# A change to a kernel

A Trainium2 kernel in Tile for eight cores. Each change is traced through the code before it is run; then its result is given, and at the end why.

## The inputs

From the reference program:

~~~python
kernel_name = 'mk_perceiver_d1_seqx_r2_7561ce'
~~~

The reference program's inputs, by name, type and shape, before any split over the cores:

~~~text
x: bfloat16 [2, 128, 512]
ctx_1024: bfloat16 [2, 2048, 512]
L0_xattn_Wq: bfloat16 [512, 512]
L0_xattn_bq: bfloat16 [512]
L0_xattn_Wk: bfloat16 [512, 512]
L0_xattn_bk: bfloat16 [512]
L0_xattn_Wv: bfloat16 [512, 512]
L0_xattn_bv: bfloat16 [512]
L0_xattn_Wo: bfloat16 [512, 512]
L0_xattn_bo: bfloat16 [512]
L0_attn_W_Q: bfloat16 [512, 512]
L0_attn_W_K: bfloat16 [512, 512]
L0_attn_W_V: bfloat16 [512, 512]
L0_ffn_W_r: bfloat16 [512, 512]
L0_ffn_W_k: bfloat16 [512, 512]
L0_ffn_W_v: bfloat16 [512, 512]
L0_ffn_mu_r: bfloat16 [512]
L0_ffn_mu_k: bfloat16 [512]
~~~

## The kernel

This version passes the check below.

~~~python
import numpy as np
import ml_dtypes
import concourse.bass as bass
import concourse.tile as tile
from concourse import mybir
ALU = mybir.AluOpType
ACT = mybir.ActivationFunctionType
AX = mybir.AxisListType
ET = mybir.EngineType
BF = mybir.dt.bfloat16
F32 = mybir.dt.float32
I32 = mybir.dt.int32
RG = [list(range(8))]
SCALE = float(1.0 / np.sqrt(32.0))
EPS = 1e-5
SAFE = 36.0
TW = ("L0_attn_W_Q", "L0_attn_W_K", "L0_attn_W_V", "L0_ffn_W_r", "L0_ffn_W_k", "L0_ffn_W_v")
VECS = ("L0_xattn_bq", "L0_xattn_bk", "L0_xattn_bv", "L0_xattn_bo", "L0_ffn_mu_r", "L0_ffn_mu_k")
def input_shard_spec():
    spec = {w: (("core_b", "hbm"), "core_a") for w in TW}
    spec["ctx_1024"] = ("core_a", ("core_b", "hbm"), None)
    return spec
def _const_tables():
    n = np.arange(128)
    ident = (n[:, None] == n[None, :]).astype(np.float32)
    b, j, p8 = n // 32, (n // 8) % 4, n % 8
    perm = (n[:, None] == (j * 32 + b * 8 + p8)[None, :]).astype(np.float32)
    negm = np.where(n[:, None] % 8 == n[None, :] % 8, 0.0, -30000.0).astype(np.float32)
    blk = (n[:, None] // 32 == np.arange(4)[None, :]).astype(np.float32)
    big = np.concatenate([ident, blk, perm, negm], axis=1).astype(ml_dtypes.bfloat16)
    hal = np.ones((8, 128, 1), np.float32)
    hal[0] = 0.0
    return big, hal
def kernel(tc, ins, outs):
    nc = tc.nc
    out = outs[0]
    big_np, hal_np = _const_tables()
    c_big = nc.inline_tensor(big_np, name="c_big")
    c_hal = nc.inline_tensor(hal_np, name="c_hal")
    with (
        tc.sbuf_pool(name="sb", bufs=1) as sb,
        tc.psum_pool(name="ps", bufs=1) as ps,
        tc.manual_schedule(),
    ):
        def two(tag, name):
            return ps.tile([128, 2, 512], F32, name=name, tag=tag)
        def one(tag, name, dt=F32):
            return ps.tile([128, 512] if dt == F32 else [128, 1024], dt, name=name, tag=tag)
        def tl(shape, name, dt=BF, **kw):
            return sb.tile(shape, dt, name=name, **kw)
        junk = tl([128, 512], "junk")
        nc.vector.memset(junk[:], 0.0)
        xall = tl([128, 2, 512], "xall")
        ctxT = tl([128, 4, 512], "ctxT")
        wq = tl([128, 4, 512], "wq")
        wk = tl([128, 4, 512], "wk")
        wv = tl([128, 4, 512], "wv")
        wo = tl([128, 4, 512], "wo")
        w6 = tl([128, 6, 2, 128], "w6")
        veca = tl([8, 128], "veca")
        vecb = tl([16, 128], "vecb")
        ib = tl([128, 132], "ib")
        pn = tl([128, 256], "pn")
        hal = tl([128, 1], "hal", F32)
        xo = tl([32, 512], "xo")
        def w4(name, lo, hi):
            return ins[name].rearrange("(k p) f -> p k f", p=128)[:, :, lo:hi]
        nc.scalar.dma_start_transpose(out=ctxT[:], in_=ins["ctx_1024"][0])
        nc.scalar.preload_act_table_set("natural_log_exp_and_others")
        nc.sync.dma_start(out=xall[:], in_=ins["x"].rearrange("b q f -> q b f"))
        nc.sync.dma_start(out=ib[:], in_=c_big[:, 0:132])
        nc.sync.dma_start(out=wk[:, :, 0:256], in_=w4("L0_xattn_Wk", 0, 256))
        nc.sync.dma_start(out=wq[:, :, 0:256], in_=w4("L0_xattn_Wq", 0, 256))
        def vec_load(i):
            dst = veca[4 * i : 4 * i + 4, :] if i < 2 else vecb[4 * i - 8 : 4 * i - 4, :]
            nc.gpsimd.dma_start(out=dst, in_=ins[VECS[i]].rearrange("(a f) -> a f", a=4))
        vec_load(0)
        vec_load(1)
        nc.gpsimd.dma_start(out=wk[:, :, 256:512], in_=w4("L0_xattn_Wk", 256, 512))
        nc.gpsimd.dma_start(out=wq[:, :, 256:512], in_=w4("L0_xattn_Wq", 256, 512))
        nc.gpsimd.dma_start(out=wv[:], in_=w4("L0_xattn_Wv", 0, 512))
        for i in range(2, 6):
            vec_load(i)
        for i, w in enumerate(TW):
            nc.sync.dma_start_transpose(out=w6[:, i], in_=ins[w][:, :])
        pid_sp = nc.sync.partition_id()
        nc.sync.dma_start(out=wo[:], in_=w4("L0_xattn_Wo", 0, 512))
        nc.sync.dma_start(out=pn[:], in_=c_big[:, 132:388])
        for a in range(2):
            nc.sync.dma_start(out=xo[16 * a : 16 * a + 16, :], in_=ins["x"][a, bass.ds(pid_sp * 16, 16), :])
        nc.sync.dma_start(out=hal[:], in_=c_hal[bass.ds(pid_sp, 1), :, :].rearrange("a p f -> p (a f)"))
        ident = ib[:, 0:128]
        blk = ib[:, 128:132]
        perm = pn[:, 0:128]
        negm = pn[:, 128:256]
        ones = tl([128, 128], "ones")
        onem = tl([128, 128], "onem")
        onec = tl([128, 1], "onec", F32)
        ism = tl([128, 32], "ism")
        nc.gpsimd.memset(ones[:], 1.0)
        nc.gpsimd.memset(onem[:], 1.0 / 512.0)
        nc.gpsimd.memset(onec[:], 1.0)
        epsc = tl([128, 1], "epsc", F32)
        nc.vector.memset(epsc[:], EPS)
        pid_v = nc.vector.partition_id()
        prev = (pid_v + 7) % 8
        av = pid_v // 4
        wt = tl([128, 8, 12, 128], "wt")
        rcv = tl([128, 8, 128], "rcv")
        hrc = tl([128, 8, 10], "hrc")
        fin = tl([64, 8, 256], "fin")
        with tc.collective(
            replica_groups=RG, shared_outs=[wt[:], rcv[:], hrc[:], fin[:]], sems=5
        ) as cc:
            s_w0, s_a, s_w1, s_h, s_f = cc.sems
            def wbcast(h):
                inc = cc.remote_dma_broadcast_einops(
                    wt[:, :, 6 * h : 6 * h + 6, :],
                    w6[:, 3 * h : 3 * h + 3].rearrange("p w k d -> p (w k) d"),
                    remote_sem=(s_w0, s_w1)[h],
                    repeat="R p w f -> S p R w f",
                )
                cc.wait_inc((s_w0, s_w1)[h], inc, acquire=[wt[:, :, 6 * h : 6 * h + 6, :]])
            t = one("B0", "warm")
            for i in range(10):
                nc.tensor.matmul(t[:], lhsT=junk[:, 0:128], rhs=junk[:], start=True, stop=True)
            xb = xall[:, bass.ds(av, 1), :].rearrange("p a f -> p (a f)")
            st = tl([128, 6], "st", F32)
            mv = tl([128, 2], "mv", F32)
            nc.vector.bn_stats(st[:], xb)
            nc.vector.bn_aggr(mv[:], st[:])
            lv = tl([128, 1], "lv", F32)
            rs = tl([128, 1], "rs", F32)
            nc.scalar.activation(lv[:], mv[:, 1:2], ACT.Ln, bias=epsc[:])
            nc.scalar.activation(rs[:], lv[:], ACT.Exp, scale=-0.5)
            xn = tl([128, 512], "xn")
            nc.vector.tensor_scalar(xn[:], xb, mv[:, 0:1], rs[:], ALU.subtract, ALU.mult)
            vcol = tl([128, 24], "vcol", F32)
            bqs = tl([128, 4], "bqs", F32)
            t = one("T", "pveca", BF)
            nc.tensor.transpose(t[:, 0:8], veca[:, :], ident[0:8, 0:8])
            nc.vector.tensor_copy(vcol[:, 0:8], t[:, 0:8])
            nc.vector.tensor_scalar(bqs[:], vcol[:, 0:4], SCALE, None, ALU.mult)
            bk, bo = vcol[:, 4:8], vcol[:, 12:16]
            kT = tl([128, 4, 512], "kT")
            qT = tl([128, 4, 128], "qT")
            qa = tl([128, 4, 128], "qa")
            xnT = tl([128, 4, 128], "xnT")
            kmx = tl([128, 4], "kmx", F32)
            kbl = tl([128, 4, 4], "kbl")
            viob = tl([128, 4], "viob")
            vjk = tl([128, 4, 4], "vjk")
            cnt = tl([128, 4], "cnt", F32)
            safe = tl([128, 4], "safe", F32)
            slot = [0]
            def nxt():
                slot[0] += 1
                return "B%d" % (slot[0] % 3)
            kt_ = {}
            qt_ = {}
            def kproj(m, lo=0, hi=4):
                if lo == 0:
                    kt_[m] = one(nxt(), "k%d" % m)
                for k in range(lo, hi):
                    nc.tensor.matmul(
                        kt_[m][:],
                        lhsT=wk[:, k, m * 128 : (m + 1) * 128],
                        rhs=ctxT[:, k, :],
                        start=(k == 0),
                        stop=(k == 3),
                    )
            def kevac(m):
                if m < 2:
                    nc.scalar.activation(kT[:, m], kt_[m][:], ACT.Identity, bias=bk[:, m : m + 1])
                else:
                    nc.vector.tensor_scalar(kT[:, m], kt_[m][:], bk[:, m : m + 1], None, ALU.add)
            def kmax(m):
                nc.vector.tensor_reduce(
                    kmx[:, m : m + 1], kT[:, m], axis=AX.X, op=ALU.max, apply_absolute_value=True
                )
            def kblk(m):
                nc.vector.tensor_scalar(kbl[:, m], blk, kmx[:, m : m + 1], None, ALU.mult)
            def qproj(m):
                qt_[m] = one(nxt(), "q%d" % m)
                for k in range(4):
                    nc.tensor.matmul(
                        qt_[m][:, 0:128],
                        lhsT=wq[:, k, m * 128 : (m + 1) * 128],
                        rhs=xnT[:, k, :],
                        start=(k == 0),
                        stop=(k == 3),
                    )
            def qevac(m):
                nc.vector.tensor_scalar(qT[:, m], qt_[m][:, 0:128], SCALE, bqs[:, m : m + 1], ALU.mult, ALU.add)
            def qabs(m):
                nc.vector.scalar_tensor_tensor(qa[:, m], qT[:, m], -1.0, qT[:, m], ALU.mult, ALU.max)
            tb = one("T", "bnd")
            def bound(g):
                nc.tensor.matmul(
                    tb[:, 16 * g : 16 * g + 4], lhsT=qa[:, g, :], rhs=kbl[:, g, :], start=True, stop=True
                )
            def viol(g):
                nc.vector.tensor_scalar(
                    vjk[:, g], tb[:, 16 * g : 16 * g + 4], SAFE, 0.0, ALU.is_gt, ALU.max, accum_out=viob[:, g : g + 1]
                )
            def gate(g):
                nc.tensor.matmul(
                    tb[:, 16 * g + 8 : 16 * g + 9], lhsT=ones[:], rhs=viob[:, g : g + 1], start=True, stop=True
                )
            def safeg(g):
                nc.vector.tensor_scalar(safe[:, g : g + 1], tb[:, 16 * g + 8 : 16 * g + 9], 0.5, None, ALU.is_lt)
            pts = [tl([128, 4, 4, 128], "pt%d" % g) for g in range(4)]
            def scores(g, i):
                t = two("P%d" % i, "st%d%d" % (g, i))
                for kt in range(4):
                    for j in (2 * i, 2 * i + 1):
                        nc.tensor.matmul(
                            t[:, j % 2, kt * 128 : (kt + 1) * 128],
                            lhsT=kT[32 * j : 32 * j + 32, g, kt * 128 : (kt + 1) * 128],
                            rhs=qT[32 * j : 32 * j + 32, g, :],
                            start=True,
                            stop=True,
                        )
                return t
            def expo(g, i, t):
                nc.scalar.activation(
                    pts[g][:, 2 * i : 2 * i + 2].rearrange("p j k q -> p j (k q)"),
                    t[:],
                    ACT.Exp,
                    scale=safe[:, g : g + 1],
                )
            v = tl([128, 4, 512], "v")
            def vproj(s):
                t = one(nxt(), "v%d" % s)
                for k in range(4):
                    nc.tensor.matmul(
                        t[:],
                        lhsT=ctxT[:, k, s * 128 : (s + 1) * 128],
                        rhs=wv[:, k, :],
                        start=(k == 0),
                        stop=(k == 3),
                    )
                nc.vector.tensor_copy(v[:, s], t[:])
            snd = tl([128, 8, 2, 4, 16], "snd")
            def pv(g):
                for z in range(2):
                    t = one(nxt(), "pv%d%d" % (g, z))
                    for kt in range(4):
                        for j in range(4):
                            nc.tensor.matmul(
                                t[32 * j : 32 * j + 32, 0:128],
                                lhsT=ones[:, 0:32] if z else v[:, kt, g * 128 + 32 * j : g * 128 + 32 * j + 32],
                                rhs=pts[g][:, j, kt, :],
                                start=(kt == 0),
                                stop=(kt == 3),
                            )
                    dst, src = snd[:, :, z, g, :], t[:, 0:128].rearrange("p (s q) -> p s q", s=8)
                    if g == 3 and z:
                        nc.scalar.copy(dst, src)
                    else:
                        nc.vector.tensor_copy(dst, src)
            t = one(nxt(), "pxt", BF)
            for k in range(4):
                nc.tensor.transpose(t[:, k * 128 : (k + 1) * 128], xn[:, k * 128 : (k + 1) * 128], ident)
            nc.scalar.copy(xnT[:].rearrange("p a b -> p (a b)"), t[:, 0:512])
            sc = {}
            kproj(0)
            kevac(0)
            qproj(0)
            qevac(0)
            kproj(1)
            kevac(1)
            kmax(0)
            qabs(0)
            kblk(0)
            sc[0] = scores(0, 0)
            sc[1] = scores(0, 1)
            qproj(1)
            qevac(1)
            bound(0)
            viol(0)
            qabs(1)
            kproj(2, 0, 2)
            gate(0)
            safeg(0)
            expo(0, 0, sc[0])
            expo(0, 1, sc[1])
            kmax(1)
            kblk(1)
            kproj(2, 2, 4)
            qproj(2)
            bound(1)
            viol(1)
            kevac(2)
            kproj(3, 0, 2)
            gate(1)
            safeg(1)
            kmax(2)
            qevac(2)
            qabs(2)
            kblk(2)
            kproj(3, 2, 4)
            sc[0] = scores(1, 0)
            expo(1, 0, sc[0])
            qproj(3)
            bound(2)
            viol(2)
            kevac(3)
            gate(2)
            safeg(2)
            sc[1] = scores(1, 1)
            expo(1, 1, sc[1])
            kmax(3)
            qevac(3)
            qabs(3)
            kblk(3)
            vproj(0)
            bound(3)
            viol(3)
            sc[0] = scores(2, 0)
            expo(2, 0, sc[0])
            gate(3)
            safeg(3)
            vproj(1)
            sc[1] = scores(2, 1)
            expo(2, 1, sc[1])
            t = one(nxt(), "pvecb", BF)
            nc.tensor.transpose(t[:, 0:16], vecb[:, :], ident[0:16, 0:16])
            nc.vector.tensor_copy(vcol[:, 8:24], t[:, 0:16])
            vproj(2)
            sc[0] = scores(3, 0)
            expo(3, 0, sc[0])
            vproj(3)
            sc[1] = scores(3, 1)
            expo(3, 1, sc[1])
            mur, muk = vcol[:, 16:20], vcol[:, 20:24]
            omr = tl([128, 4], "omr", F32)
            omk = tl([128, 4], "omk", F32)
            bvb = tl([128, 4], "bvb")
            hsnd = tl([128, 10], "hsnd")
            nc.vector.tensor_copy(bvb[:], vcol[:, 8:12])
            nc.vector.tensor_scalar(omk[:], muk, -1.0, 1.0, ALU.mult, ALU.add)
            nc.vector.tensor_scalar(omr[:], mur, -1.0, 1.0, ALU.mult, ALU.add)
            nc.vector.memset(hsnd[:, 9:10], 0.0)
            nc.vector.tensor_reduce(cnt[:, 0:1], safe[:], axis=AX.X, op=ALU.min)
            nc.vector.tensor_scalar(omk[:], omk[:], hal[:], None, ALU.mult)
            nc.vector.tensor_scalar(omr[:], omr[:], hal[:], None, ALU.mult)
            nc.vector.tensor_scalar(hsnd[:, 8:9], cnt[:, 0:1], 0.5, None, ALU.is_lt)
            for g in range(4):
                pv(g)
            wbcast(0)
            inc_a = cc.remote_dma_broadcast_einops(
                rcv[:],
                snd[:].rearrange("p s z g q -> p s (z g q)"),
                remote_sem=s_a,
                rearrange="R p S f -> S p R f",
            )
            cc.wait_inc(s_a, inc_a, acquire=[rcv[:]])
            wbcast(1)
            def wtl(w):
                return lambda k, m: wt[:, 4 * (k // 2) + m, 2 * w + k % 2, :]
            def mm44(dst, lhs, rhs, start, stop=True):
                for m in range(4):
                    for k in range(4):
                        nc.tensor.matmul(
                            dst[:, m * 32 : (m + 1) * 32],
                            lhsT=lhs(k, m),
                            rhs=rhs[:, k],
                            start=start and k == 0,
                            stop=stop and k == 3 and (start or m == 3),
                        )
            def woT(k, m):
                return wo[:, k, m * 128 : (m + 1) * 128]
            t = one("T", "pbv")
            for m in range(4):
                for k in range(4):
                    nc.tensor.matmul(
                        t[:, m : m + 1], lhsT=woT(k, m), rhs=bvb[:, k : k + 1], start=(k == 0), stop=(k == 3)
                    )
            bsum = tl([128, 4], "bsum", F32)
            nc.vector.tensor_tensor(bsum[:], t[:, 0:4], bo, ALU.add)
            t = one("B0", "pxo", BF)
            for k in range(4):
                nc.tensor.transpose(t[:, k * 32 : (k + 1) * 32], xo[:, k * 128 : (k + 1) * 128], ident[0:32, 0:32])
            xpb = tl([128, 4, 32], "xpb", F32)
            nc.vector.tensor_tensor(
                xpb[:],
                t[:, 0:128].rearrange("p (a b) -> p a b", a=4),
                bsum[:].unsqueeze(2).to_broadcast([128, 4, 32]),
                ALU.add,
            )
            xhi = tl([128, 128], "xhi")
            xlo = tl([128, 128], "xlo")
            xpf = xpb[:].rearrange("p a b -> p (a b)")
            nc.vector.tensor_copy(xhi[:], xpf)
            nc.vector.tensor_tensor(xlo[:], xpf, xhi[:], ALU.subtract)
            res_t = one("B1", "res")
            res = res_t[:, 0:128]
            nc.tensor.matmul(res, lhsT=ident, rhs=xhi[:], start=True, stop=False)
            nc.tensor.matmul(res, lhsT=ident, rhs=xlo[:], start=False, stop=False)
            res2_t = one("B2", "res2")
            res2 = res2_t[:, 0:128]
            nc.tensor.matmul(res2, lhsT=ident, rhs=xhi[:], start=True, stop=False)
            nc.tensor.matmul(res2, lhsT=ident, rhs=xlo[:], start=False, stop=False)
            def qkv(dst, lhs, cols):
                lo, hi = cols
                for k in range(4):
                    for j in range(4):
                        nc.tensor.matmul(
                            dst[32 * j : 32 * j + 32, lo * 128 : hi * 128],
                            lhsT=lhs(k),
                            rhs=wt[:, 4 * (k // 2) : 4 * (k // 2) + 4, :, 32 * j : 32 * j + 32].rearrange(
                                "p m (w kk) d -> p kk w m d", kk=2
                            )[:, k % 2, lo:hi],
                            start=(k == 0),
                            stop=(k == 3),
                        )
            wsum = tl([128, 384], "wsum", F32)
            t = two("P0", "pws")
            qkv(t[:, 0], lambda k: ones[:, 0:32], (0, 3))
            nc.scalar.copy(wsum[:], t[:, 0, 0:384])
            for j in range(4):
                nc.gpsimd.tensor_copy(ism[32 * j : 32 * j + 32, :], ident[32 * j : 32 * j + 32, 32 * j : 32 * j + 32])
            rv = rcv[:].rearrange("p (a i) f -> p a i f", a=2)
            z1 = tl([128, 2, 2, 64], "z1")
            nc.vector.tensor_tensor(z1[:], rv[:, :, 0:2, 64:128], rv[:, :, 2:4, 64:128], ALU.add)
            z2 = tl([128, 2, 64], "z2", F32)
            nc.vector.tensor_tensor(z2[:], z1[:, :, 0], z1[:, :, 1], ALU.add)
            lz = tl([128, 128], "lz", F32)
            rz = tl([128, 128], "rz", F32)
            nc.scalar.activation(lz[:], z2[:].rearrange("p a f -> p (a f)"), ACT.Ln)
            nc.scalar.activation(rz[:], lz[:], ACT.Exp, scale=-1.0)
            o1 = tl([128, 2, 2, 64], "o1")
            nc.vector.tensor_tensor(o1[:], rv[:, :, 0:2, 0:64], rv[:, :, 2:4, 0:64], ALU.add)
            o2 = tl([128, 2, 64], "o2", F32)
            nc.vector.tensor_tensor(o2[:], o1[:, :, 0], o1[:, :, 1], ALU.add)
            atb = tl([128, 4, 32], "atb")
            nc.vector.tensor_tensor(
                atb[:].rearrange("p g (a q) -> p a g q", a=2),
                o2[:].rearrange("p a (g q) -> p a g q", g=4),
                rz[:].rearrange("p (a g q) -> p a g q", a=2, g=4),
                ALU.mult,
            )
            mm44(res, woT, atb, False)
            x1b = tl([128, 4, 32], "x1b")
            nc.vector.tensor_copy(x1b[:].rearrange("p a b -> p (a b)"), res)
            tst = one("T", "pst")
            for c in (0, 1):
                for k in range(4):
                    for j in range(4):
                        nc.tensor.matmul(
                            tst[32 * j : 32 * j + 32, 0:1] if c == 0 else tst[32 * j : 32 * j + 32, 32:64],
                            lhsT=x1b[:, k, :],
                            rhs=onem[:, 0:1] if c == 0 else x1b[:, k, :],
                            start=(k == 0),
                            stop=(k == 3),
                        )
            xl = lambda k: x1b[:, k, :]
            tK = one("B0", "pK")
            tQ = two("P0", "pQ")
            tV = two("P1", "pV")
            qkv(tK, xl, (1, 2))
            qkv(tQ[:, 0], xl, (0, 1))
            qkv(tV[:, 0], xl, (2, 3))
            mm44(res2, woT, atb, False, False)
            nmean = tl([128, 1], "nmean", F32)
            nc.vector.tensor_scalar(nmean[:], tst[:, 0:1], -1.0, None, ALU.mult)
            gj = tl([128, 32], "gj", F32)
            esq = tl([128, 1], "esq", F32)
            nc.vector.scalar_tensor_tensor(
                gj[:], tst[:, 32:64], 1.0 / 512.0, ism[:], ALU.mult, ALU.mult, accum_out=esq[:]
            )
            var1 = tl([128, 1], "var1", F32)
            nc.vector.tensor_scalar(var1[:], tst[:, 0:1], nmean[:], esq[:], ALU.mult, ALU.add)
            lv1 = tl([128, 1], "lv1", F32)
            rs1 = tl([128, 1], "rs1", F32)
            nc.scalar.activation(lv1[:], var1[:], ACT.Ln, bias=epsc[:])
            nc.scalar.activation(rs1[:], lv1[:], ACT.Exp, scale=-0.5)
            kc = tl([128, 128], "kc", F32)
            krow = tl([128, 4, 32], "krow")
            nc.vector.scalar_tensor_tensor(
                kc[:], wsum[:, 128:256], nmean[:], tK[:, 128:256], ALU.mult, ALU.add
            )
            nc.vector.tensor_scalar(krow[:].rearrange("p a b -> p (a b)"), kc[:], rs1[:], None, ALU.mult)
            qc = tl([128, 4, 32], "qc", F32)
            nc.vector.scalar_tensor_tensor(
                qc[:].rearrange("p a b -> p (a b)"), wsum[:, 0:128], nmean[:], tQ[:, 0, 0:128], ALU.mult, ALU.add
            )
            qm = tl([128, 4], "qm", F32)
            nc.vector.tensor_reduce(qm[:], qc[:], axis=AX.X, op=ALU.max)
            qs = tl([128, 4, 32], "qs", F32)
            nc.vector.tensor_tensor(qs[:], qc[:], qm[:].unsqueeze(2).to_broadcast([128, 4, 32]), ALU.subtract)
            qe = tl([128, 4, 32], "qe", F32)
            nc.scalar.activation(qe[:], qs[:], ACT.Exp, scale=rs1[:])
            vrow = tl([128, 4, 32], "vrow")
            nc.vector.scalar_tensor_tensor(
                vrow[:].rearrange("p a b -> p (a b)"),
                wsum[:, 256:384],
                nmean[:],
                tV[:, 0, 256:384],
                ALU.mult,
                ALU.add,
            )
            tk = one("B0", "ptk")
            tvp = one("T", "ptv")
            for hq in range(4):
                for b in range(4):
                    nc.tensor.matmul(
                        tk[32 * b : 32 * b + 32, 32 * hq : 32 * hq + 32],
                        lhsT=krow[:, hq, :],
                        rhs=perm[:, 32 * b : 32 * b + 32],
                        start=True,
                        stop=True,
                    )
            tkv = tk[:, 0:128].rearrange("p (h q) -> p h q", q=8)
            km = tl([128, 8], "km", F32)
            nc.vector.tensor_reduce(km[:], tkv.rearrange("p h q -> p q h"), axis=AX.X, op=ALU.max)
            ks = tl([128, 16, 8], "ks", F32)
            nc.vector.tensor_tensor(ks[:], tkv, km[:].unsqueeze(1).to_broadcast([128, 16, 8]), ALU.subtract)
            ke = tl([128, 16, 8], "ke")
            nc.scalar.activation(ke[:], ks[:], ACT.Exp)
            qsum = tl([128, 4], "qsum", F32)
            nc.vector.tensor_reduce(qsum[:], qe[:], axis=AX.X, op=ALU.add)
            qr = tl([128, 4], "qr", F32)
            nc.vector.reciprocal(qr[:], qsum[:])
            qn = tl([128, 4, 32], "qn")
            nc.vector.scalar_tensor_tensor(
                qn[:], qe[:], rs1[:], qr[:].unsqueeze(2).to_broadcast([128, 4, 32]), ALU.mult, ALU.mult
            )
            for b in range(4):
                for hq in range(4):
                    nc.tensor.matmul(
                        tvp[32 * hq : 32 * hq + 32, 32 * b : 32 * b + 32],
                        lhsT=perm[:, 32 * b : 32 * b + 32],
                        rhs=vrow[:, hq, :],
                        start=True,
                        stop=True,
                    )
            vb = tl([128, 4, 32], "vb")
            nc.scalar.copy(vb[:].rearrange("p a b -> p (a b)"), tvp[:, 0:128])
            tq = one("B1", "ptq")
            for hq in range(4):
                for b in range(4):
                    nc.tensor.matmul(
                        tq[32 * b : 32 * b + 32, 32 * hq : 32 * hq + 32],
                        lhsT=qn[:, hq, :],
                        rhs=perm[:, 32 * b : 32 * b + 32],
                        start=True,
                        stop=True,
                    )
            ta = [two("P%d" % i, "pa%d" % i) for i in range(2)]
            for b in range(4):
                nc.tensor.matmul(ta[b // 2][:, b % 2, 0:128], lhsT=ident, rhs=negm, start=True, stop=False)
            ksum = tl([128, 8], "ksum", F32)
            nc.vector.tensor_reduce(ksum[:], ke[:].rearrange("p h q -> p q h"), axis=AX.X, op=ALU.add)
            kr = tl([128, 8], "kr", F32)
            nc.vector.reciprocal(kr[:], ksum[:])
            qb = tl([128, 16, 8], "qb")
            nc.vector.tensor_tensor(
                qb[:],
                tq[:, 0:128].rearrange("p (h q) -> p h q", q=8),
                kr[:].unsqueeze(1).to_broadcast([128, 16, 8]),
                ALU.mult,
            )
            kef = ke[:].rearrange("p h q -> p (h q)")
            qbf = qb[:].rearrange("p h q -> p (h q)")
            for b in range(4):
                nc.tensor.matmul(
                    ta[b // 2][:, b % 2, 0:128],
                    lhsT=kef[32 * b : 32 * b + 32, :],
                    rhs=qbf[32 * b : 32 * b + 32, :],
                    start=False,
                    stop=True,
                )
            am = tl([128, 4, 128], "am")
            nc.vector.tensor_scalar(am[:, 0:2], ta[0][:, :, 0:128], 0.0, None, ALU.max)
            nc.scalar.activation(am[:, 2:4], ta[1][:, :, 0:128], ACT.Relu)
            for b in range(4):
                for j in range(4):
                    nc.tensor.matmul(
                        res2[32 * j : 32 * j + 32, :].rearrange("p (h b q) -> p b h q", h=4, b=4)[:, b],
                        lhsT=vb[:, b, :],
                        rhs=am[:, b].rearrange("p (h j q) -> p j h q", h=4, j=4)[:, j],
                        start=False,
                        stop=(b == 3),
                    )
            x2b = tl([128, 4, 32], "x2b")
            sq2 = tl([128, 4, 32], "sq2")
            nc.vector.tensor_copy(x2b[:].rearrange("p a b -> p (a b)"), res2)
            nc.scalar.activation(sq2[:].rearrange("p a b -> p (a b)"), res2, ACT.Square)
            tl2 = one("B0", "pl2")
            for o, src in ((0, x2b), (1, sq2)):
                for k in range(4):
                    nc.tensor.matmul(
                        tl2[:, 32 * o : 32 * o + 32],
                        lhsT=onem[:],
                        rhs=src[:, k, :],
                        start=(k == 0),
                        stop=(k == 3),
                    )
            ty = one("B1", "pty")
            nc.tensor.matmul(ty[0:64, 0:256], lhsT=ident[:, 0:64], rhs=junk[:, 0:256], start=True, stop=False)
            x2p = tl([128, 2, 2, 16, 2], "x2p")
            nc.gpsimd.tensor_copy(
                x2p[:].rearrange("p l a q h -> p h l a q"),
                x2b[:].rearrange("p (h l) (a q) -> p h l a q", h=2, a=2),
            )
            def rows(src, stop):
                for l in range(2):
                    for a in range(2):
                        nc.tensor.matmul(
                            ty[32 * a : 32 * a + 32, l * 128 : l * 128 + 128],
                            lhsT=src[:, l, a].rearrange("p q h -> p (q h)"),
                            rhs=ident,
                            start=False,
                            stop=(stop and l == 1),
                        )
            msq = tl([128, 32], "msq", F32)
            nc.scalar.activation(msq[:], tl2[:, 0:32], ACT.Square)
            var2 = tl([128, 32], "var2", F32)
            nc.vector.tensor_tensor(var2[:], tl2[:, 32:64], msq[:], ALU.subtract)
            lv2 = tl([128, 32], "lv2", F32)
            rs2 = tl([128, 32], "rs2")
            nc.scalar.activation(lv2[:], var2[:], ACT.Ln, bias=epsc[:])
            nc.scalar.activation(rs2[:], lv2[:], ACT.Exp, scale=-0.5)
            xc = tl([128, 4, 32], "xc")
            nc.vector.tensor_tensor(
                xc[:], x2b[:], tl2[:, 0:32].unsqueeze(1).to_broadcast([128, 4, 32]), ALU.subtract
            )
            mixed = {}
            for nm_, mu in (("r", mur), ("k", muk)):
                a_ = tl([128, 4, 32], "a" + nm_)
                b_ = tl([128, 4, 32], "b" + nm_)
                nc.vector.tensor_tensor(a_[:], xc[:], mu.unsqueeze(2).to_broadcast([128, 4, 32]), ALU.mult)
                mixed[nm_] = (a_, b_)
            nc.vector.tensor_tensor(
                hsnd[:, 0:8].rearrange("p (k a) -> p k a", a=2),
                xc[:].rearrange("p k (a q) -> p k a q", a=2)[:, :, :, 15],
                rs2[:].rearrange("p (a q) -> p a q", a=2)[:, :, 15].unsqueeze(1).to_broadcast([128, 4, 2]),
                ALU.mult,
            )
            inc_h = cc.remote_dma_broadcast_einops(hrc[:], hsnd[:], remote_sem=s_h, repeat="R p f -> S p R f")
            cc.wait_inc(s_h, inc_h, acquire=[hrc[:]])
            rb = rs2[:].unsqueeze(1).to_broadcast([128, 4, 32])
            xa = {}
            xp = {}
            for nm_ in ("r", "k"):
                a_, b_ = mixed[nm_]
                xa[nm_] = tl([128, 4, 32], "xa" + nm_)
                nc.vector.tensor_tensor(xa[nm_][:], a_[:], rb, ALU.mult)
            xs = tl([128, 4, 32], "xs")
            nc.vector.tensor_tensor(xs[:], xc[:], rb, ALU.mult)
            for nm_ in ("r", "k"):
                xp[nm_] = tl([128, 4, 2, 16], "xp" + nm_)
                nc.vector.tensor_tensor(
                    xp[nm_][:, :, :, 1:16],
                    xs[:].rearrange("p k (a q) -> p k a q", a=2)[:, :, :, 0:15],
                    xa[nm_][:].rearrange("p k (a q) -> p k a q", a=2)[:, :, :, 0:15],
                    ALU.subtract,
                )
            tr = two("P0", "pfr")
            tkf = two("P1", "pfk")
            tf = {1: tr[:, 0], 0: tkf[:, 0]}
            for i in range(2):
                nc.tensor.matmul(tf[i][:, 0:128], lhsT=ident, rhs=junk[:, 0:128], start=True, stop=False)
            mm44(tf[1], wtl(3), xa["r"], False, False)
            mm44(tf[0], wtl(4), xa["k"], False, False)
            hv = hrc[:, bass.ds(prev, 1), 0:8].rearrange("p r (k a) -> p (r k) a", a=2)
            for nm_, om in (("r", omr), ("k", omk)):
                nc.vector.tensor_tensor(
                    xp[nm_][:, :, :, 0], hv, om[:].unsqueeze(2).to_broadcast([128, 4, 2]), ALU.mult
                )
            def mm44b(dst, w, src):
                for m in range(4):
                    for k in range(4):
                        nc.tensor.matmul(
                            dst[:, m * 32 : (m + 1) * 32],
                            lhsT=wtl(w)(k, m),
                            rhs=src[:, k].rearrange("p a q -> p (a q)"),
                            start=False,
                            stop=(k == 3 and m == 3),
                        )
            mm44b(tf[1], 3, xp["r"])
            mm44b(tf[0], 4, xp["k"])
            eh = tl([128, 128], "eh", F32)
            nc.vector.tensor_scalar(eh[:], tf[1][:, 0:128], -43.0, None, ALU.max)
            krl = tl([128, 128], "krl")
            nc.scalar.activation(krl[:], tf[0][:, 0:128], ACT.Relu)
            ka = tl([128, 4, 32], "ka")
            nc.vector.tensor_tensor(ka[:].rearrange("p a b -> p (a b)"), krl[:], krl[:], ALU.mult)
            e1 = tl([128, 128], "e1", F32)
            e2 = tl([128, 128], "e2", F32)
            rg = tl([128, 128], "rg", F32)
            nc.scalar.activation(e1[:], eh[:], ACT.Exp, scale=-1.0)
            nc.scalar.activation(e2[:], e1[:], ACT.Ln, bias=onec[:])
            nc.scalar.activation(rg[:], e2[:], ACT.Exp, scale=-1.0)
            tv = one("T", "pfv")
            mm44(tv, wtl(5), ka, True)
            rows(x2p, False)
            yb = tl([128, 2, 2, 16, 2], "yb")
            nc.vector.tensor_tensor(
                yb[:].rearrange("p l a q h -> p h l a q"),
                tv[:, 0:128].rearrange("p (h l a q) -> p h l a q", h=2, l=2, a=2),
                rg[:].rearrange("p (h l a q) -> p h l a q", h=2, l=2, a=2),
                ALU.mult,
            )
            rows(yb, True)
            yo = tl([64, 256], "yo")
            nc.vector.tensor_copy(yo[:], ty[0:64, 0:256])
            inc_f = cc.remote_dma_broadcast_einops(fin[:], yo[:], remote_sem=s_f, repeat="R p f -> S p R f")
            cc.wait_inc(s_f, inc_f, acquire=[fin[:]])
        for a in range(2):
            (nc.sync, nc.scalar)[a].dma_start(
                out=out[a].rearrange("(r q) (h f) -> (q h) r f", q=16, h=2),
                in_=fin[32 * a : 32 * a + 32],
            )
~~~

## The check

Each version is built for the chip and then run in the instruction-level simulator with its race detector on. The run must end, and the outputs must be finite and agree with the reference within bounds. A version can fail by a data race, a semaphore race, a deadlock, NaN or inf, wrong values, a read of memory that it has not written, or a refusal by the build. The simulator fills memory that was never written with NaN and refuses most reads of bytes that still belong to an earlier tile. Tile gives a tile its slot at its first write; tiles of one tag take their slots in the order in which the code first writes them, while other ready work may be reordered; a deadlock over slots is found when the kernel is built.

## Change 1, to the kernel above

~~~diff
--- before.py
+++ after.py
@@ -193,6 +193,9 @@
             def qevac(m):
                 nc.vector.tensor_scalar(qT[:, m], qt_[m][:, 0:128], SCALE, bqs[:, m : m + 1], ALU.mult, ALU.add)
             def qabs(m):
+                if m < 2:
+                    nc.scalar.activation(qa[:, m], qT[:, m], ACT.Abs)
+                    return
                 nc.vector.scalar_tensor_tensor(qa[:, m], qT[:, m], -1.0, qT[:, m], ALU.mult, ALU.max)
             tb = one("T", "bnd")
             def bound(g):
@@ -230,109 +233,125 @@
                     scale=safe[:, g : g + 1],
                 )
             v = tl([128, 4, 512], "v")
-            def vproj(s):
-                t = one(nxt(), "v%d" % s)
-                for k in range(4):
-                    nc.tensor.matmul(
-                        t[:],
+            vt_ = {}
+            def vproj(s, lo=0, hi=4):
+                if lo == 0:
+                    vt_[s] = one(nxt(), "v%d" % s)
+                for k in range(lo, hi):
+                    nc.tensor.matmul(
+                        vt_[s][:],
                         lhsT=ctxT[:, k, s * 128 : (s + 1) * 128],
                         rhs=wv[:, k, :],
                         start=(k == 0),
                         stop=(k == 3),
                     )
-                nc.vector.tensor_copy(v[:, s], t[:])
+            def vevac(s):
+                nc.vector.tensor_copy(v[:, s], vt_[s][:])
             snd = tl([128, 8, 2, 4, 16], "snd")
-            def pv(g):
-                for z in range(2):
-                    t = one(nxt(), "pv%d%d" % (g, z))
-                    for kt in range(4):
-                        for j in range(4):
-                            nc.tensor.matmul(
-                                t[32 * j : 32 * j + 32, 0:128],
-                                lhsT=ones[:, 0:32] if z else v[:, kt, g * 128 + 32 * j : g * 128 + 32 * j + 32],
-                                rhs=pts[g][:, j, kt, :],
-                                start=(kt == 0),
-                                stop=(kt == 3),
-                            )
-                    dst, src = snd[:, :, z, g, :], t[:, 0:128].rearrange("p (s q) -> p s q", s=8)
-                    if g == 3 and z:
-                        nc.scalar.copy(dst, src)
-                    else:
-                        nc.vector.tensor_copy(dst, src)
+            def pv(g, z, eng):
+                t = one(nxt(), "pv%d%d" % (g, z))
+                for kt in range(4):
+                    for j in range(4):
+                        nc.tensor.matmul(
+                            t[32 * j : 32 * j + 32, 0:128],
+                            lhsT=ones[:, 0:32] if z else v[:, kt, g * 128 + 32 * j : g * 128 + 32 * j + 32],
+                            rhs=pts[g][:, j, kt, :],
+                            start=(kt == 0),
+                            stop=(kt == 3),
+                        )
+                dst, src = snd[:, :, z, g, :], t[:, 0:128].rearrange("p (s q) -> p s q", s=8)
+                if eng == "a":
+                    nc.scalar.copy(dst, src)
+                else:
+                    nc.vector.tensor_copy(dst, src)
             t = one(nxt(), "pxt", BF)
             for k in range(4):
                 nc.tensor.transpose(t[:, k * 128 : (k + 1) * 128], xn[:, k * 128 : (k + 1) * 128], ident)
             nc.scalar.copy(xnT[:].rearrange("p a b -> p (a b)"), t[:, 0:512])
             sc = {}
+            def sc_exp(g, i):
+                expo(g, i, scores(g, i))
             kproj(0)
             kevac(0)
             qproj(0)
             qevac(0)
+            qabs(0)
             kproj(1)
             kevac(1)
             kmax(0)
-            qabs(0)
+            qproj(1)
+            qevac(1)
+            qabs(1)
             kblk(0)
             sc[0] = scores(0, 0)
             sc[1] = scores(0, 1)
-            qproj(1)
-            qevac(1)
             bound(0)
             viol(0)
-            qabs(1)
             kproj(2, 0, 2)
             gate(0)
             safeg(0)
             expo(0, 0, sc[0])
             expo(0, 1, sc[1])
+            kproj(2, 2, 4)
             kmax(1)
             kblk(1)
-            kproj(2, 2, 4)
             qproj(2)
+            kproj(3, 0, 2)
             bound(1)
+            kevac(2)
             viol(1)
-            kevac(2)
-            kproj(3, 0, 2)
+            qevac(2)
+            kproj(3, 2, 4)
+            sc[0] = scores(1, 0)
             gate(1)
             safeg(1)
+            expo(1, 0, sc[0])
+            qproj(3)
             kmax(2)
-            qevac(2)
             qabs(2)
             kblk(2)
-            kproj(3, 2, 4)
-            sc[0] = scores(1, 0)
-            expo(1, 0, sc[0])
-            qproj(3)
+            sc_exp(1, 1)
+            vproj(0, 0, 2)
             bound(2)
+            kevac(3)
             viol(2)
-            kevac(3)
+            qevac(3)
+            vproj(0, 2, 4)
+            sc[0] = scores(2, 0)
             gate(2)
             safeg(2)
-            sc[1] = scores(1, 1)
-            expo(1, 1, sc[1])
+            expo(2, 0, sc[0])
             kmax(3)
-            qevac(3)
             qabs(3)
             kblk(3)
-            vproj(0)
+            vproj(1, 0, 2)
+            sc_exp(2, 1)
+            vproj(1, 2, 4)
             bound(3)
+            vevac(0)
             viol(3)
-            sc[0] = scores(2, 0)
-            expo(2, 0, sc[0])
+            vproj(2, 0, 2)
+            sc[0] = scores(3, 0)
             gate(3)
             safeg(3)
-            vproj(1)
-            sc[1] = scores(2, 1)
-            expo(2, 1, sc[1])
-            t = one(nxt(), "pvecb", BF)
+            expo(3, 0, sc[0])
+            vevac(1)
+            vproj(2, 2, 4)
+            vevac(2)
+            sc_exp(3, 1)
+            vproj(3)
+            vevac(3)
+            pv(0, 1, "v")
+            pv(1, 1, "v")
+            pv(2, 1, "v")
+            pv(0, 0, "v")
+            pv(1, 0, "v")
+            pv(2, 0, "v")
+            pv(3, 1, "a")
+            pv(3, 0, "v")
+            t = one("T", "pvecb", BF)
             nc.tensor.transpose(t[:, 0:16], vecb[:, :], ident[0:16, 0:16])
             nc.vector.tensor_copy(vcol[:, 8:24], t[:, 0:16])
-            vproj(2)
-            sc[0] = scores(3, 0)
-            expo(3, 0, sc[0])
-            vproj(3)
-            sc[1] = scores(3, 1)
-            expo(3, 1, sc[1])
             mur, muk = vcol[:, 16:20], vcol[:, 20:24]
             omr = tl([128, 4], "omr", F32)
             omk = tl([128, 4], "omk", F32)
@@ -346,8 +365,6 @@
             nc.vector.tensor_scalar(omk[:], omk[:], hal[:], None, ALU.mult)
             nc.vector.tensor_scalar(omr[:], omr[:], hal[:], None, ALU.mult)
             nc.vector.tensor_scalar(hsnd[:, 8:9], cnt[:, 0:1], 0.5, None, ALU.is_lt)
-            for g in range(4):
-                pv(g)
             wbcast(0)
             inc_a = cc.remote_dma_broadcast_einops(
                 rcv[:],
@@ -371,37 +388,6 @@
                         )
             def woT(k, m):
                 return wo[:, k, m * 128 : (m + 1) * 128]
-            t = one("T", "pbv")
-            for m in range(4):
-                for k in range(4):
-                    nc.tensor.matmul(
-                        t[:, m : m + 1], lhsT=woT(k, m), rhs=bvb[:, k : k + 1], start=(k == 0), stop=(k == 3)
-                    )
-            bsum = tl([128, 4], "bsum", F32)
-            nc.vector.tensor_tensor(bsum[:], t[:, 0:4], bo, ALU.add)
-            t = one("B0", "pxo", BF)
-            for k in range(4):
-                nc.tensor.transpose(t[:, k * 32 : (k + 1) * 32], xo[:, k * 128 : (k + 1) * 128], ident[0:32, 0:32])
-            xpb = tl([128, 4, 32], "xpb", F32)
-            nc.vector.tensor_tensor(
-                xpb[:],
-                t[:, 0:128].rearrange("p (a b) -> p a b", a=4),
-                bsum[:].unsqueeze(2).to_broadcast([128, 4, 32]),
-                ALU.add,
-            )
-            xhi = tl([128, 128], "xhi")
-            xlo = tl([128, 128], "xlo")
-            xpf = xpb[:].rearrange("p a b -> p (a b)")
-            nc.vector.tensor_copy(xhi[:], xpf)
-            nc.vector.tensor_tensor(xlo[:], xpf, xhi[:], ALU.subtract)
-            res_t = one("B1", "res")
-            res = res_t[:, 0:128]
-            nc.tensor.matmul(res, lhsT=ident, rhs=xhi[:], start=True, stop=False)
-            nc.tensor.matmul(res, lhsT=ident, rhs=xlo[:], start=False, stop=False)
-            res2_t = one("B2", "res2")
-            res2 = res2_t[:, 0:128]
-            nc.tensor.matmul(res2, lhsT=ident, rhs=xhi[:], start=True, stop=False)
-            nc.tensor.matmul(res2, lhsT=ident, rhs=xlo[:], start=False, stop=False)
             def qkv(dst, lhs, cols):
                 lo, hi = cols
                 for k in range(4):
@@ -419,6 +405,37 @@
             t = two("P0", "pws")
             qkv(t[:, 0], lambda k: ones[:, 0:32], (0, 3))
             nc.scalar.copy(wsum[:], t[:, 0, 0:384])
+            t = one("T", "pbv")
+            for m in range(4):
+                for k in range(4):
+                    nc.tensor.matmul(
+                        t[:, m : m + 1], lhsT=woT(k, m), rhs=bvb[:, k : k + 1], start=(k == 0), stop=(k == 3)
+                    )
+            bsum = tl([128, 4], "bsum", F32)
+            nc.vector.tensor_tensor(bsum[:], t[:, 0:4], bo, ALU.add)
+            t = one("B0", "pxo", BF)
+            for k in range(4):
+                nc.tensor.transpose(t[:, k * 32 : (k + 1) * 32], xo[:, k * 128 : (k + 1) * 128], ident[0:32, 0:32])
+            xpb = tl([128, 4, 32], "xpb", F32)
+            nc.vector.tensor_tensor(
+                xpb[:],
+                t[:, 0:128].rearrange("p (a b) -> p a b", a=4),
+                bsum[:].unsqueeze(2).to_broadcast([128, 4, 32]),
+                ALU.add,
+            )
+            xhi = tl([128, 128], "xhi")
+            xlo = tl([128, 128], "xlo")
+            xpf = xpb[:].rearrange("p a b -> p (a b)")
+            nc.vector.tensor_copy(xhi[:], xpf)
+            nc.vector.tensor_tensor(xlo[:], xpf, xhi[:], ALU.subtract)
+            res_t = one("B1", "res")
+            res = res_t[:, 0:128]
+            nc.tensor.matmul(res, lhsT=ident, rhs=xhi[:], start=True, stop=False)
+            nc.tensor.matmul(res, lhsT=ident, rhs=xlo[:], start=False, stop=False)
+            res2_t = one("B2", "res2")
+            res2 = res2_t[:, 0:128]
+            nc.tensor.matmul(res2, lhsT=ident, rhs=xhi[:], start=True, stop=False)
+            nc.tensor.matmul(res2, lhsT=ident, rhs=xlo[:], start=False, stop=False)
             for j in range(4):
                 nc.gpsimd.tensor_copy(ism[32 * j : 32 * j + 32, :], ident[32 * j : 32 * j + 32, 32 * j : 32 * j + 32])
             rv = rcv[:].rearrange("p (a i) f -> p a i f", a=2)
@@ -462,7 +479,6 @@
             qkv(tK, xl, (1, 2))
             qkv(tQ[:, 0], xl, (0, 1))
             qkv(tV[:, 0], xl, (2, 3))
-            mm44(res2, woT, atb, False, False)
             nmean = tl([128, 1], "nmean", F32)
             nc.vector.tensor_scalar(nmean[:], tst[:, 0:1], -1.0, None, ALU.mult)
             gj = tl([128, 32], "gj", F32)
@@ -512,6 +528,7 @@
                         start=True,
                         stop=True,
                     )
+            mm44(res2, woT, atb, False, False)
             tkv = tk[:, 0:128].rearrange("p (h q) -> p h q", q=8)
             km = tl([128, 8], "km", F32)
             nc.vector.tensor_reduce(km[:], tkv.rearrange("p h q -> p q h"), axis=AX.X, op=ALU.max)
~~~

### Trace

1. Hunks in order.
 - `qabs`: m < 2 goes to ACT as `ACT.Abs`, `qT[:, m]` to `qa[:, m]`.
 - `vproj` takes `lo`/`hi` with tiles kept in `vt_`, and `vevac` is split off. `pv(g, z, eng)` now does one plane per call.
 - The attention sequence is reordered. `pvecb` moves from a `nxt()` slot to tag T and comes after all `pv` calls. Tags B0–B2, P0, P1, T.
 - The old `pv` loop before `wbcast(0)` is removed.
 - `pbv`, `pxo`, `res`, `res2` (T, B0, B1, B2) move behind `pws` (P0).
 - `mm44(res2, woT, atb, False, False)` moves from after `qkv(tV...)` to after the `tk` matmuls.

2. `ACT.Abs`. The operands are bf16 SBUF tiles, legal for ScalarE. Is a table switch or a missing function possible? The Trainium skill's page on activation LUTs says that cheap functions, abs among them, are in every set, so `natural_log_exp_and_others` serves. The value equals max(-q, q), which the DVE form computes. Writer of the source: `qevac(0)` and `qevac(1)` stand before `qabs(0)` and `qabs(1)` in the new order. Closed.

3. Slots of `nxt()`, numbered by call: pxt 1 B1, k0 2 B2, q0 3 B0, k1 4 B1, q1 5 B2, k2 6 B0, q2 7 B1, k3 8 B2, q3 9 B0, v0 10 B1, v1 11 B2, v2 12 B0, v3 13 B1. The `pv` calls take 14 to 21: B2, B0, B1, B2, B0, B1, B2, B0.

4. Does any first write come before the code line that frees its slot? Under `tc.manual_schedule()` that could be a cycle.
 - First trips: k1 in B1 follows the `xnT` copy of pxt. q1 in B2 follows `kevac(0)`. k2 in B0 follows `qevac(0)`.
 - Middle: q2 in B1 follows `kevac(1)`. k3 in B2, now `kproj(3, 0, 2)` ahead of `bound(1)`, follows `qevac(1)`, which was itself moved up. q3 in B0 follows `kevac(2)`. v0 in B1 follows `qevac(2)`. v1 in B2 follows `kevac(3)`. v2 in B0 follows `qevac(3)`.
 - Last: v3 in B1 follows `vevac(0)`. pv(0,1) in B2 follows `vevac(1)`, pv(1,1) in B0 follows `vevac(2)`, pv(2,1) in B1 follows `vevac(3)`. The five later `pv` calls each follow a copy three calls earlier.
 Every release stands earlier in the code than its taker.

5. P0 and P1. scores(1,0) comes after `expo(0, 0, sc[0])`; scores(1,1), inside `sc_exp(1, 1)`, after `expo(0, 1, sc[1])`. scores(2,0) follows expo(1,0), scores(2,1) follows `sc_exp(1, 1)`, scores(3,0) follows expo(2,0), scores(3,1) follows `sc_exp(2, 1)`. Placing scores(1,0) before `gate(1)` makes only its exponential wait for `safeg(1)`; `gate(1)` itself needs `viol(1)`, written earlier. No wait points forward in the code, so the engines' program orders cannot form a cycle here.

6. The bound chain. bound(g) needs `qa[:, g]` and `kbl[:, g]`. For g=0: qabs(0), kmax(0), kblk(0) all precede. g=1: kmax(1), kblk(1) precede `bound(1)`, and kevac(1) came long before. g=2: kevac(2), then kmax(2), qabs(2), kblk(2), then bound(2). g=3: kevac(3), qevac(3), kmax(3), qabs(3), kblk(3), then bound(3). Does a start flag in bank T fall between a write and its read? The order stays bound(g), viol(g), gate(g), safeg(g), and every T matmul is a complete single-matmul group, so nothing partial is lost.

7. Split accumulations. `kproj(3, 0, 2)` leaves B2 open while `bound(1)` writes T; it is closed by `kproj(3, 2, 4)`, with `kevac(3)` later still. `vproj(0, 0, 2)` leaves B1 open across bound(2) in T; `vproj(1, 0, 2)` leaves B2 open across scores(2,1) in P1; `vproj(2, 0, 2)` leaves B0 open across scores(3,0) in P0 and gate(3) in T. The PSUM page says that a first-matmul clear covers only its own 2 KiB bank, so none of these loses bits. The `kt_` and `vt_` dictionaries hold the tile between halves, and `lo == 0` creates it once. k=0 alone carries start.

8. Are all planes of `snd` written before the broadcast? The calls are (0,1), (1,1), (2,1), (0,0), (1,0), (2,0), (3,1), (3,0): eight distinct pairs. The z=0 calls read `v`, whose four `vevac` calls precede; each `pts[g]` has both exponentials earlier. Tile orders the ACT copy of (3,1) and the DVE copies against the send through `snd`.

9. `pvecb` on T: the earlier T tile `bnd` is last read by `safeg(3)`, earlier in the code. `vcol[:, 8:24]` is read first by `bvb` and `omk`, just below its copy; `mur`/`muk` are views only. No earlier line reads those columns. Next T tiles: pbv, pst, ptv, pfv, each after the preceding reader.

10. `pws` ahead of the `res` blocks. PE now waits for `wt` sooner. Could a core's send hang on the delayed work? `wbcast(0)`, the `snd` broadcast and `wbcast(1)` stand before it and need only w6 and `snd`; nothing in pbv or res feeds them. P0 was read last by expo(3,0). `pxo` takes B0 after the copy of pv(3,0), `res` takes B1 after pv(2,0), `res2` takes B2 after pv(3,1). The definitions of `woT`, `bvb` and `bo` remain above.

11. Moved `mm44` on `res2`. B2 is opened by xhi and xlo with stop False; between that and the moved call PE writes B1, T, B0, P0, P1 only. The `am` matmuls into `res2` and its copy come later. `atb` is unchanged in the meantime, and the sum loses no term. PE order to `tvp` in T is not disturbed.

12. Tile count is unchanged: three B banks, T, two 2-bank P tags, eight banks. No SBUF tile is added, and the collective's five semaphores keep their uses.

13. The riskiest new access is `kproj(3, 0, 2)` taking B2 ahead of `bound(1)`; the earlier `qevac(1)` closes it. No fault remains, so the forecast is a pass, with leftover doubt on builder behaviour for `ACT.Abs`.

Verdict before the run: it passes the check (chance of passing: 90 in 100).

### Result

The version passed the check.

## Why change 1 passed

A near version read memory that it had not written, or went out of bounds:

~~~text
concourse.bass_interp.WorkerFailure: Worker process crashed during simulation: 1 (exit code 1), 2 (exit code 1), 3 (exit code 1), 4 (exit code 1), 5 (exit code 1), 6 (exit code 1), 7 (exit code 1), 8 (exit code 1)
Worker 1 raised RuntimeError: Attempt to read data for sbuf tensor safe_199 (id: 45) accessed memory that's uninitialized
(The other workers' errors are in this exception's `raised`, and on stderr.)
~~~

From that version to this one:

~~~diff
--- before.py
+++ after.py
@@ -303,7 +303,8 @@
             qevac(2)
             kproj(3, 2, 4)
-            sc_exp(1, 0)
+            sc[0] = scores(1, 0)
             gate(1)
             safeg(1)
+            expo(1, 0, sc[0])
             qproj(3)
             kmax(2)
@@ -317,7 +318,8 @@
             qevac(3)
             vproj(0, 2, 4)
-            sc_exp(2, 0)
+            sc[0] = scores(2, 0)
             gate(2)
             safeg(2)
+            expo(2, 0, sc[0])
             kmax(3)
             qabs(3)
@@ -330,7 +332,8 @@
             viol(3)
             vproj(2, 0, 2)
-            sc_exp(3, 0)
+            sc[0] = scores(3, 0)
             gate(3)
             safeg(3)
+            expo(3, 0, sc[0])
             vevac(1)
             vproj(2, 2, 4)
~~~

The place most easily broken is the read of `safe[:, g : g + 1]` as the exponential's scale. The change issues `scores(1, 0)`, `scores(2, 0)` and `scores(3, 0)` ahead of `gate(g)` and `safeg(g)`, and `safeg` is the only writer of that column.

What keeps it right is that the exponential is split off: `expo(1, 0, sc[0])` stands after `safeg(1)`, and likewise for groups 2 and 3. The remaining `sc_exp(1, 1)`, `sc_exp(2, 1)` and `sc_exp(3, 1)` also come after their `safeg`.

The near version wrote `sc_exp(1, 0)`, `sc_exp(2, 0)` and `sc_exp(3, 0)` before `gate` and `safeg`. The read was then traced before its write, so no dependency on the later `safeg` could make it wait. Its message names `safe_199` as uninitialized; the first such read is likely `expo(1, 0)`, since `expo(0, ...)` follows `safeg(0)` in both versions.

The deciding rule, from the code and that message: of the writes to the bytes it reads, in straight code, Tile makes a read depend only on those that stand before it in the code. The slots also hold: every first write of a B, P or T tile follows, in code order, the last read of the tile it replaces.

The trace in hindsight. The forecast was right. Step 5 comes nearest to the deciding point: it says that placing scores(1,0) early "makes only its exponential wait for `safeg(1)`". That holds because the exponential is written after `safeg(1)`, a condition the step does not state or check for groups 2 and 3. Step 13 names the B2 slot of k3 as the riskiest access; that slot is safe, but the near version shows the sharper edge was `safe`. The recounted slots of step 3 agree, 21 calls in all. The pass settles the doubt about `ACT.Abs` for the build and the simulator; a chip run is not run.

To carry over. When a change fuses or reorders a producer-consumer pair around a per-group column such as `safe`, check for every group that the writer stands before the reader in the code, because a read traced first waits for no later write.
